# A change to a kernel

A Trainium2 kernel in raw Bass. Each change is traced through the code before it is run; then its result is given, and at the end why.

## The inputs

From the reference program:

~~~python
kernel_name = 'mk_adaln_d1_jaxref_r8_7c9596'
~~~

The reference program's inputs, by name, type and shape:

~~~text
L0_attn_x: float32 [4, 1024, 128]
L0_attn_W_q: float32 [128, 128]
L0_attn_W_k: float32 [128, 128]
L0_attn_W_v: float32 [128, 128]
L0_attn_W_o: float32 [128, 128]
L0_attn_gn_weight: float32 [128]
L0_attn_gn_bias: float32 [128]
L0_ffn_router_w: float32 [8, 128]
L0_ffn_router_b: float32 [8]
L0_ffn_w1: float32 [8, 512, 128]
L0_ffn_b1: float32 [8, 512]
L0_ffn_w2: float32 [8, 128, 512]
L0_ffn_b2: float32 [8, 128]
L0_ffn_ln_w: float32 [128]
L0_ffn_ln_b: float32 [128]
L0_c: float32 [4, 128]
L0_wmod: float32 [128, 768]
~~~

## The kernel

This version passes the check below. Parts that the changes do not touch are left out, as marked.

~~~python
from contextlib import ExitStack
import numpy as np
import concourse.bass as bass
from concourse import mybir
F32 = mybir.dt.float32
I32 = mybir.dt.int32
ACT = mybir.ActivationFunctionType
ALU = mybir.AluOpType
AX = mybir.AxisListType
P = 128
HEADS = 16
DH = P // HEADS
BATCHES = 4
SEQ = 1024
TILES = BATCHES * SEQ // P
TPB = SEQ // P
C = 64
CPT = P // C
GROUPS = 4
HPG = HEADS // GROUPS
EXPERTS = 8
FF = 512
FC = FF // P
TOKENS = TILES * P
TOP_K = 2
SLOTS = 256
NS = SLOTS // P
REGION = TOKENS + SLOTS
NOWHERE = 8 * TOKENS
ROW = P + 1
WIDE = 4
RING = 4
STEPS = -(-(TOP_K * TOKENS // SLOTS + EXPERTS - 1) // RING) * RING
EPS = 1e-5
EPS_FFN = 1e-12
def shape_constants():
    gamma = 1.0 - 2.0 ** (-5.0 - np.arange(HEADS, dtype=np.float64))
    head = np.arange(P) // DH
    j, i = np.arange(C)[:, None], np.arange(C)[None, :]
    decay = np.where(i >= j, gamma[:, None, None] ** np.maximum(i - j, 0), 0.0) / np.sqrt(DH)
    decay = np.tile(decay.transpose(1, 0, 2).reshape(C, HEADS * C), (CPT, 1))
    qdec = np.tile(gamma[head][:, None] ** (np.arange(C)[None, :] + 1) / np.sqrt(DH), (1, CPT))
    kdec = np.zeros((P, CPT, P))
    for c in range(CPT):
        kdec[c * C:(c + 1) * C, c] = gamma[head][None, :] ** (C - 1 - np.arange(C)[:, None])
    same = (head[:, None] == head[None, :]).astype(np.float64)
    n = np.arange(TILES * CPT)
    last = n % (TPB * CPT) == TPB * CPT - 1
    tables = {
        "ident": np.eye(P),
        "same_head": same,
        "head_mean": same / DH,
        "decay": decay,
        "qdec": qdec,
        "kdec": kdec.reshape(P, -1),
        "lane": (np.arange(P)[:, None] % 32 // DH == np.arange(HPG)[None, :]),
        "carry": np.where(last[None, :], 0.0, gamma[head][:, None] ** C),
        "keep": np.tile(1.0 - last[None, CPT - 1::CPT], (P, 1)),
        "before": (np.arange(P)[:, None] < np.arange(P)[None, :]),
        "ones": np.ones((P, P)),
        "region": np.tile(REGION * np.arange(EXPERTS)[None, :], (P, 1)),
        "token": np.arange(P)[:, None] + P * np.arange(TILES)[None, :],
        "rank": np.tile(np.arange(EXPERTS, 0, -1.0)[None, :], (P, 1)),
    }
    return {k: np.ascontiguousarray(v, np.float32) for k, v in tables.items()}
def plan_tables():
    e = np.arange(EXPERTS)
    tables = {
        "fill": np.tile(SLOTS * np.arange(TOKENS // SLOTS), EXPERTS),
        "upto": (e[None, :] <= e[:, None]).ravel(),
        "step": np.repeat(np.arange(STEPS), EXPERTS),
        "index": np.arange(STEPS),
        "start": REGION * e,
    }
    return {k: np.ascontiguousarray(v, np.float32) for k, v in tables.items()}
WEIGHTS = [("wqT", P), ("wkT", P), ("wvT", P), ("wkT2", P), ("woT", P), ("wmod", 6 * P), ("cT", BATCHES),
           ("gn_w", 1), ("gn_b", 1), ("rwT", EXPERTS), ("r_b", EXPERTS), ("ln_w", P), ("ln_b", P)]
EXPERT_COLS = FF + FC * P + FC + P
def offsets(widths):
    at, out = 0, {}
    for name, n in widths:
        out[name] = (at, at + n)
        at += n
    return out, at
def build(nc, x, weights, consts, experts, plan, out):
    const_at, const_cols = offsets([(k, v.shape[1]) for k, v in shape_constants().items()])
    weight_at, weight_cols = offsets(WEIGHTS)
    plan_at, plan_cols = offsets([(k, len(v)) for k, v in plan_tables().items()])
    dispatch = nc.dram_tensor("dispatch", (EXPERTS * REGION + SLOTS, ROW), F32).ap()
    returned = nc.dram_tensor("returned", (TOP_K * TOKENS, P), F32).ap()
    with ExitStack() as ctx:
        def sb(name, cols, parts=P, dtype=F32):
            return ctx.enter_context(nc.sbuf_tensor(name, [parts, cols], dtype))
        def sem(name):
            return ctx.enter_context(nc.semaphore(name))
        CONST = sb("CONST", const_cols)
        WGT = sb("WGT", weight_cols)
        def const(name):
            return CONST[:, const_at[name][0]:const_at[name][1]]
        def wgt(name):
            return WGT[:, weight_at[name][0]:weight_at[name][1]]
        X = sb("X", TILES * P)
        YT = sb("YT", TILES * P)
        ROWS = [sb(f"ROWS_{k}", TILES * ROW) for k in range(TOP_K)]
        CHOICE = sb("CHOICE", TOP_K * TILES)
# ... lines 106 to 116 left out
        MOD = sb("MOD", BATCHES * 4 * P)
        gate = sb("gate", 2 * BATCHES * P)
        WOG = sb("WOG", BATCHES * P)
        LNW, LNB = sb("LNW", BATCHES * P), sb("LNB", BATCHES * P)
# ... lines 121 to 124 left out
        hT = [sb(f"hT_{p}", P) for p in range(2)]
        qS = [sb(f"qS_{p}", P) for p in range(2)]
        Qm = [sb(f"Qm_{p}", HPG * P) for p in range(2)]
        KV = [sb(f"KV_{p}", 2 * P) for p in range(2)]
        Kd = [sb(f"Kd_{p}", CPT * P) for p in range(2)]
        Qd = [sb(f"Qd_{p}", P) for p in range(2)]
        PR = [sb(f"PR_{p}", HEADS * C) for p in range(2)]
        ySB = [sb(f"ySB_{p}", P) for p in range(2)]
        UM = sb("UM", CPT * P)
        STATE = [sb(f"STATE_{n}", P) for n in range(4)]
# ... lines 135 to 138 left out
        BE = TPB * EXPERTS
        route = sb("route", 4 * BE)
        CHOSEN = sb("CHOSEN", BE)
        CHOSEN_BEFORE = sb("CHOSEN_BEFORE", BE + EXPERTS)
        topv = sb("topv", 4 * TPB)
        slotf = sb("slotf", TOP_K * TPB)
        SLOT = sb("SLOT", TOP_K * TILES, dtype=I32)
        PLAN = sb("PLAN", plan_cols, 1)
        plan_w = sb("plan_w", 4 * EXPERTS + 2 * STEPS * EXPERTS + 4 * STEPS + EXPERTS * (TOKENS // SLOTS), 1)
        STEP_START = sb("STEP_START", STEPS, 1, I32)
        STEP_EXPERT = sb("STEP_EXPERT", STEPS, 1, I32)
        FILLED = sb("FILLED", EXPERTS, 1, I32)
        PADDING = sb("PADDING", NS * ROW)
        IN = [sb(f"IN_{r}", NS * ROW) for r in range(RING)]
        EW = [sb(f"EW_{r}", EXPERT_COLS) for r in range(RING)]
        DEST = [sb(f"DEST_{p}", NS, dtype=I32) for p in range(2)]
        INT = [sb(f"INT_{p}", SLOTS) for p in range(2)]
        HID = [sb(f"HID_{f}", SLOTS) for f in range(FC)]
        RES = [sb(f"RES_{p}", SLOTS) for p in range(2)]
        tick = sb("tick", 2)
        BACK = [sb(f"BACK_{p}", TOP_K * WIDE * P) for p in range(2)]
        fin = [sb(f"fin_{p}", WIDE * P) for p in range(2)]
        fstat = sb("fstat", TILES * 6)
        bank = [ctx.enter_context(nc.psum_tensor(f"bank{n}", [P, 512], F32)) for n in range(8)]
        TB, QB, KB, YB = bank[0], bank[1], bank[2], bank[3]
        SC = bank[4:8]
        x_loaded = [sem(f"x_loaded{b}") for b in range(BATCHES)]
        const_loaded, wgt_loaded = sem("const_loaded"), sem("wgt_loaded")
        dve_chain, act_step, pool_step, silu_ready = sem("dve_chain"), sem("act_step"), sem("pool_step"), sem("silu_ready")
# ... lines 168 to 170 left out
        h0_ready, h0T_ready, hT_ready = sem("h0_ready"), sem("h0T_ready"), sem("hT_ready")
        q_ready, kv_ready, qm_ready = sem("q_ready"), sem("kv_ready"), sem("qm_ready")
        kvs_ready, qd_ready = sem("kvs_ready"), sem("qd_ready")
        sc_ready, p_ready = sem("sc_ready"), sem("p_ready")
        u_ready, um_ready, s_ready = sem("u_ready"), sem("um_ready"), sem("s_ready")
        y_ready, ysb_ready, yT_ready, YT_ready = sem("y_ready"), sem("ysb_ready"), sem("yT_ready"), sem("YT_ready")
# ... lines 177 to 196 left out
        def need(eng, s, value):
            if isinstance(value, int) and value <= 0:
                return
            eng.wait_ge(s, value)
        def tile_loop(eng, step):
            step(0, 0)
            step(1, 1)
            with eng.Fori(1, TILES // 2 - 1) as pair:
                step(2 * pair, 0)
                step(2 * pair + 1, 1)
            step(TILES - 2, 0)
            step(TILES - 1, 1)
        def group_loop(eng, step):
            step(0, 0)
            step(1, 1)
            with eng.Fori(1, TILES // WIDE // 2 - 1) as pair:
                step(2 * pair, 0)
                step(2 * pair + 1, 1)
            step(TILES // WIDE - 2, 0)
            step(TILES // WIDE - 1, 1)
        def expert_loop(eng, step):
            for r in range(RING):
                step(r, r)
            with eng.Fori(1, STEPS // RING - 1) as turn:
                for r in range(RING):
                    step(RING * turn + r, r)
            for r in range(RING):
                step(STEPS - RING + r, r)
        def cols(tensor, t, n=P):
            return tensor[:, t * n:(t + 1) * n] if isinstance(t, int) else tensor[:, bass.ds(t * n, n)]
        def last_tile(t):
            return isinstance(t, int) and t == TILES - 1
        def first_tile(t):
            return isinstance(t, int) and t == 0
        @block.sync
        def _(sp):
            x_v = x.rearrange("b (n p) d -> p b n d", p=P)
            for b in range(BATCHES):
                sp.dma_start(X[:, b * SEQ:(b + 1) * SEQ].rearrange("p (n d) -> p n d", d=P), x_v[:, b])\
                  .then_inc(x_loaded[b], 16)
                if b == 0:
                    sp.dma_start(WGT[:, :], weights).then_inc(wgt_loaded, 16)
                    sp.dma_start(CONST[:, :], consts).then_inc(const_loaded, 16)
            sp.dma_start(PLAN[:, :], plan).then_inc(plan_loaded, 16)
            sp.wait_ge(plan_ready, 3)
            for e in range(EXPERTS):
                end = sp.value_load(FILLED[0:1, e:e + 1], min_val=e * REGION, max_val=e * REGION + TOKENS)
                sp.dma_start(dispatch[bass.ds(end, SLOTS), :].rearrange("(n p) d -> p n d", p=P),
                             PADDING[:, :].rearrange("p (n d) -> p n d", d=ROW)).then_inc(padded, 16)
            sp.dma_start(dispatch[EXPERTS * REGION:, :].rearrange("(n p) d -> p n d", p=P),
                         PADDING[:, :].rearrange("p (n d) -> p n d", d=ROW)).then_inc(padded, 16)
            sp.wait_ge(padded, 16 * (EXPERTS + 1))
            def load_weights(i, r):
                need(sp, res_ready, i - RING + 1)
                e = sp.value_load(cols(STEP_EXPERT, i, 1), min_val=0, max_val=EXPERTS - 1)
                sp.dma_start(EW[r][:, :], experts[bass.ds(e, 1)].rearrange("a p n -> p (a n)")).then_inc(ew_loaded[r], 16)
            def load_rows(i, r):
                start = sp.value_load(cols(STEP_START, i, 1), min_val=0, max_val=EXPERTS * REGION)
                sp.dma_start(IN[r][:, :].rearrange("p (n d) -> p n d", d=ROW),
                             dispatch[bass.ds(start, SLOTS), :].rearrange("(n p) d -> p n d", p=P))\
                  .then_inc(in_loaded[r], 16)
            def load_step(i, r):
                if not (isinstance(i, int) and i < RING):
                    load_weights(i, r)
                load_rows(i, r)
            for r in range(RING):
                load_weights(r, r)
            sp.wait_ge(scattered, 16 * TOP_K * TILES)
            expert_loop(sp, load_step)
            for p in range(2):
                sp.wait_ge(sent_back[p], 16 * NS * STEPS // 2)
            back_v = returned.rearrange("(k g n p) d -> g p k n d", k=TOP_K, n=WIDE, p=P)
            out_v = out.rearrange("b (g n p) d -> (b g) p n d", n=WIDE, p=P)
            def at_group(view, g):
                return view[g] if isinstance(g, int) else view[bass.ds(g, 1)]
            def load_back(g, p):
                need(sp, sum_b, WIDE * (g - 1))
                dst = BACK[p][:, :].rearrange("p (k n d) -> p k n d", k=TOP_K, d=P)
                for k in range(TOP_K):
                    src = back_v[g][:, k] if isinstance(g, int) else \
                        back_v[bass.ds(g, 1), :, k].rearrange("g p n d -> p (g n) d")
                    sp.dma_start(dst[:, k], src).then_inc(back_loaded[p], 16)
            def store(g, p):
                need(sp, fin_ready, g + 1)
                dst = out_v[g] if isinstance(g, int) else out_v[bass.ds(g, 1)].rearrange("g p n d -> p (g n) d")
                sp.dma_start(dst, fin[p][:, :].rearrange("p (n d) -> p n d", d=P)).then_inc(stored[p], 16)
            group_loop(sp, load_back)
            group_loop(sp, store)
            for p in range(2):
                sp.wait_ge(stored[p], 16 * TILES // WIDE // 2)
        @block.gpsimd
        def _(pool):
            nc.gpsimd.memset(minus_half[:, :], -0.5).then_inc(pool_step, 1)
            nc.gpsimd.memset(STATE[0][:, :], 0.0).then_inc(pool_step, 1)
            nc.gpsimd.memset(CHOSEN_BEFORE[:, :], 0.0).then_inc(pool_step, 1)
            nc.gpsimd.memset(tick[:, :], 0.0).then_inc(pool_step, 1)
            nc.gpsimd.memset(PADDING[:, :], 0.0).then_inc(pool_step, 1)
            pool.wait_ge(pool_step, 5)
            pad = PADDING[:, :].rearrange("p (n d) -> p n d", d=ROW)
            nc.gpsimd.memset(pad[:, :, P:ROW], float(NOWHERE)).then_inc(pool_step, 1)
            step = [0]
            def rsqrt(dst, src):
                step[0] += 1
                pool.wait_ge(var_ready, step[0])
                n = dst.shape[1]
                nc.gpsimd.tensor_tensor(dst, src, minus_half[:, 0:n], ALU.pow).then_inc(rstd_ready, 1)
            for b in range(BATCHES):
                rsqrt(rstd1[:, b * TPB:(b + 1) * TPB], var[:, b * TPB:(b + 1) * TPB])
            rsqrt(gsc[:, 0:BATCHES], gsc[:, BATCHES:2 * BATCHES])
            for b in range(BATCHES):
                at = slice(b * TPB, (b + 1) * TPB)
                rsqrt(rstd2[:, at], var[:, at])
            for b in range(BATCHES):
                pool.wait_ge(slot_ready, b + 1)
                pool.wait_ge(row_ready, 2 * TOP_K * (b + 1))
                for n in range(TPB):
                    t = b * TPB + n
                    for k in range(TOP_K):
                        at = (b * TOP_K + k) * TPB + n
                        nc.gpsimd.indirect_dma_start(
                            dispatch, bass.IndirectOffsetOnAxis(SLOT[:, at:at + 1], 0),
                            ROWS[k][:, t * ROW:(t + 1) * ROW], None).then_inc(scattered, 16)
            def send_back(i, r):
                p = r % 2
                need(pool, tick_done, i)
                need(pool, res_ready, i + 1)
                nc.gpsimd.tensor_tensor(tick[:, 0:1], tick[:, 1:2], tick[:, 1:2], ALU.add).then_inc(tick_done, 1)
                for n in range(NS):
                    nc.gpsimd.indirect_dma_start(
                        returned, bass.IndirectOffsetOnAxis(DEST[p][:, n:n + 1], 0),
                        RES[p][:, n * P:(n + 1) * P], None,
                        bounds_check=TOP_K * TOKENS - 1, oob_is_err=False).then_inc(sent_back[p], 16)
            expert_loop(pool, send_back)
            rsqrt(rstd1[:, :], var[:, :])
        @block.scalar
        def _(act):
            act.wait_ge(wgt_loaded, 16)
            nc.scalar.activation(silu[:, 0:BATCHES], wgt("cT"), ACT.Exp, scale=-1.0).then_inc(act_step, 1)
            def front(u, p):
                need(act, h0T_ready, u + 1)
                need(act, kv_ready, u - 1)
                nc.scalar.activation(hT[p][:, :], TB[:, 0:P], ACT.Identity, bias=cols(shiftT, u, 1),
                                     scale=cols(scaleT, u, 1)).then_inc(hT_ready, 1)
            def queries(u, p):
                need(act, q_ready, u + 1)
                need(act, qd_ready, u - 1)
                nc.scalar.activation(qS[p][:, :], QB[:, 0:P], ACT.Copy)
                need(act, sc_ready, 4 * (u - 1))
                for a in range(HPG):
                    dst = Qm[p][:, :].rearrange("q (c a i) -> q c a i", c=CPT, a=HPG)[:, :, a, :]
                    last = nc.scalar.activation(dst, QB[:, 0:P].rearrange("q (c i) -> q c i", c=CPT), ACT.Copy,
                                                scale=const("lane")[:, a:a + 1])
                last.then_inc(qm_ready, 1)
            def y_back(t):
                need(act, yT_ready, t + 1)
                nc.scalar.activation(cols(YT, t), TB[:, 0:P], ACT.Copy).then_inc(YT_ready, 1)
            def step(t, p):
                if not last_tile(t):
                    front(t + 1, 1 - p)
                if not first_tile(t):
                    y_back(t - 1)
                if not last_tile(t):
                    queries(t + 1, 1 - p)
            act.wait_ge(const_loaded, 16)
            act.wait_ge(mod_read, 2)
            front(0, 0)
            queries(0, 0)
            tile_loop(act, step)
            y_back(TILES - 1)
            act.wait_ge(gn_ready, 1)
            act.wait_ge(YT_ready, TILES)
            def norm_y(g, p):
                need(act, att_ready, g - 1)
                for n in range(WIDE):
                    t = g * WIDE + n
                    last = nc.scalar.activation(yn[p][:, n * P:(n + 1) * P], cols(YT, t), ACT.Identity,
                                                bias=cols(gb_t, t, 1), scale=cols(ga_t, t, 1))
                last.then_inc(yn_ready, 1)
            group_loop(act, norm_y)
            for b in range(BATCHES):
                for p in range(2):
                    g = 2 * b + p
                    act.wait_ge(h2T_ready, g + 1)
                    need(act, lg_ready, g - 1)
                    nc.scalar.activation(h2t[p][:, :], bank[2 + p][:, :], ACT.Copy).then_inc(h2t_ready, 1)
                    for k in range(TOP_K):
                        dst = ROWS[k][:, g * WIDE * ROW:(g + 1) * WIDE * ROW].rearrange("p (n d) -> p n d", d=ROW)
                        nc.scalar.activation(dst[:, :, 0:P], h2[p][:, :].rearrange("p (n d) -> p n d", d=P), ACT.Copy)\
                            .then_inc(row_ready, 1)
                act.wait_ge(exp_in, b + 1)
                nc.scalar.activation(topv[:, 3 * TPB:4 * TPB], topv[:, 2 * TPB:3 * TPB], ACT.Exp).then_inc(exp_out, 1)
            def gelu(i, r):
                for f in range(FC):
                    need(act, hid_ps, i * FC + f + 1)
                    if f == 0:
                        need(act, moe_ready, i)
                    nc.scalar.activation(HID[f][:, :], bank[f][:, 0:SLOTS], ACT.Gelu,
                                         bias=EW[r][:, FF + FC * P + f:FF + FC * P + f + 1]).then_inc(hid_ready, 1)
            expert_loop(act, gelu)
            act.wait_ge(last_ready, 1)
            def normalise_sum(g, p):
                need(act, fin_ready, g - 1)
                need(act, stored[p], (g - p) * 8)
                for n in range(WIDE):
                    t = g * WIDE + n
                    at = t * ROW
                    src = ROWS[0][:, at:at + P] if isinstance(t, int) else ROWS[0][:, bass.ds(at, P)]
                    last = nc.scalar.activation(fin[p][:, n * P:(n + 1) * P], src, ACT.Identity,
                                                bias=cols(mean1, t, 1), scale=cols(rstd1, t, 1))
                last.then_inc(fin_a, 1)
            group_loop(act, normalise_sum)
        @block.tensor
        def _(pe):
# ... lines 410 to 416 left out
            for b in range(BATCHES):
                mm(bank[b][:, :], cols(silu_bc, b), wgt("wmod")[:, 2 * P:6 * P],
                   start=True, stop=True).then_inc(mod_ready, 1)
            def transpose_in(u, p):
                need(pe, h0_ready, u + 1)
                need(pe, YT_ready, u - 2)
                if isinstance(u, int) and u == 1:
                    pe.wait_ge(hT_ready, 1)
                nc.tensor.transpose(TB[:, 0:P], h0[p][:, :], const("ident")).then_inc(h0T_ready, 1)
            def project(u, p):
                need(pe, hT_ready, u + 1)
                need(pe, qm_ready, u)
                mm(QB[:, 0:P], wgt("wqT"), hT[p][:, :], start=True, stop=True).then_inc(q_ready, 1)
                need(pe, kvs_ready, u)
                mm(KB[:, 0:P], wgt("wkT"), hT[p][:, :], start=True, stop=True)
                mm(KB[:, P:3 * P], hT[p][:, :], WGT[:, weight_at["wvT"][0]:weight_at["wkT2"][1]],
                   start=True, stop=True, skip_group_check=True).then_inc(kv_ready, 1)
            def scores(t, p):
                need(pe, qm_ready, t + 1)
                need(pe, kvs_ready, t + 1)
                for g in range(GROUPS):
                    need(pe, p_ready, GROUPS * (t - 1) + g + 1)
                    rows = slice(32 * g, 32 * g + 32)
                    for c in range(CPT):
                        last = mm(SC[g][c * C:(c + 1) * C, 0:HPG * C], KV[p][rows, c * C:(c + 1) * C],
                                  Qm[p][rows, c * HPG * C:(c + 1) * HPG * C], start=True, stop=True)
                    last.then_inc(sc_ready, 1)
            def y_transpose(t, p):
                need(pe, ysb_ready, t + 1)
                need(pe, hT_ready, min(t + 3, TILES) if isinstance(t, int) else t + 3)
                nc.tensor.transpose(TB[:, 0:P], ySB[p][:, :], const("ident")).then_inc(yT_ready, 1)
            def state_updates(t, p):
                need(pe, ysb_ready, t)
                for c in range(CPT):
                    last = mm(YB[:, (1 + c) * P:(2 + c) * P], Kd[p][:, c * P:(c + 1) * P], KV[p][:, P:2 * P],
                              start=True, stop=True, skip_group_check=True)
                last.then_inc(u_ready, 1)
            def outputs(t, p):
                need(pe, um_ready, 2 * t + 2)
                need(pe, qd_ready, t + 1)
                need(pe, p_ready, GROUPS * (t + 1))
                need(pe, s_ready, 2 * t + 1)
                for c in range(CPT):
                    mm(YB[c * C:(c + 1) * C, 0:P], Qd[p][:, c * C:(c + 1) * C], STATE[(2 * p + c) % 4][:, :],
                       start=True, stop=False, skip_group_check=True)
                for h in range(HEADS):
                    for c in range(CPT):
                        rows = slice(c * C, (c + 1) * C)
                        last = mm(YB[rows, h * DH:(h + 1) * DH], PR[p][rows, h * C:(h + 1) * C],
                                  KV[p][rows, P + h * DH:P + (h + 1) * DH], start=False, stop=True,
                                  skip_group_check=True)
                last.then_inc(y_ready, 1)
            def step(t, p):
                if not last_tile(t):
                    transpose_in(t + 1, 1 - p)
                scores(t, p)
                if not first_tile(t):
                    y_transpose(t - 1, 1 - p)
                if not last_tile(t):
                    project(t + 1, 1 - p)
                state_updates(t, p)
                outputs(t, p)
            pe.wait_ge(const_loaded, 16)
            pe.wait_ge(mod_read, 2 + BATCHES)
            transpose_in(0, 0)
            project(0, 0)
            pe.wait_ge(pool_step, 6)
            tile_loop(pe, step)
            y_transpose(TILES - 1, 1)
            pe.wait_ge(gmean_ready, 1)
            mm(bank[4][:, 0:2 * BATCHES], const("head_mean"), gn[:, :], start=True, stop=True).then_inc(gmean_ready, 1)
            def attend(g, p):
                need(pe, yn_ready, g + 1)
                need(pe, x2_ready, g - 1)
                b = g // 2
                for n in range(WIDE):
                    last = mm(bank[p][:, n * P:(n + 1) * P], yn[p][:, n * P:(n + 1) * P], cols(WOG, b), start=True,
                              stop=True, skip_group_check=True)
                last.then_inc(att_ready, 1)
# ... lines 496 to 504 left out
                        last = nc.tensor.transpose(bank[2 + p][:, at], h2[p][:, at], const("ident"))
# ... lines 506 to 523 left out
            def transpose_rows(r):
                for n in range(NS):
                    last = nc.tensor.transpose(bank[4 + r % 2][:, n * P:(n + 1) * P], IN[r][:, n * ROW:n * ROW + P],
                                               const("ident"))
                last.then_inc(inT_ps, 1)
            def expert_step(i, r):
                p = r % 2
                for f in range(FC):
                    if f == 0:
                        need(pe, inT_ready, i + 1)
                    need(pe, hid_ready, (i - 1) * FC + f + 1)
                    mm(bank[f][:, 0:SLOTS], EW[r][:, f * P:(f + 1) * P], INT[p][:, :], start=True, stop=True)\
                        .then_inc(hid_ps, 1)
# ... lines 537 to 547 left out
            def loaded(s, r, turn):
                pe.wait_ge(s[r], 16 * (turn + 1))
            def ring_round(turn, last):
                for r in range(RING):
                    i = RING * turn + r
                    loaded(ew_loaded, r, turn)
                    expert_step(i, r)
                    if not (last and r == RING - 1):
                        rn = (r + 1) % RING
                        loaded(in_loaded, rn, turn + (r == RING - 1))
                        transpose_rows(rn)
                    second_layer(i, r)
# ... lines 560 to 566 left out
        def _(dve):
            v = nc.vector
            chain = [0]
            def link(ins):
                chain[0] += 1
                ins.then_inc(dve_chain, 1)
                dve.wait_ge(dve_chain, chain[0])
            def moments(stats, mean, variance, tmp, eps):
                s = stats.rearrange("p (t s) -> p t s", s=6)
                link(v.tensor_tensor(tmp, s[:, :, 1], s[:, :, 4], ALU.subtract))
                link(v.tensor_tensor(mean, s[:, :, 1], s[:, :, 4], ALU.add))
                link(v.tensor_scalar(mean, mean, 0.5, None, ALU.mult))
                link(v.tensor_tensor(tmp, tmp, tmp, ALU.mult))
                link(v.tensor_tensor(variance, s[:, :, 2], s[:, :, 5], ALU.add))
                link(v.tensor_scalar(variance, variance, 1.0 / P, eps, ALU.mult, ALU.add))
                v.scalar_tensor_tensor(out=variance, in0=tmp, scalar=0.25, in1=variance, op0=ALU.mult,
                                       op1=ALU.add).then_inc(var_ready, 1)
            def per_batch(ap):
                return ap.unsqueeze(2).broadcast_to((P, BATCHES, TPB))
# ... lines 586 to 611 left out
            def clamp_gate(k):
                g = mod[:, :, k, :]
                hi = gate[:, BATCHES * P:].rearrange("p (b d) -> p b d", b=BATCHES)
                link(v.scalar_tensor_tensor(out=hi, in0=g, scalar=-1.0, in1=g, op0=ALU.mult, op1=ALU.max))
                link(v.tensor_scalar(hi, hi, 0.25, None, ALU.max))
                link(v.tensor_scalar(three(gate), g, 0.0, 2.0, ALU.is_ge, ALU.mult))
                link(v.scalar_tensor_tensor(out=gate[:, 0:BATCHES * P], in0=gate[:, 0:BATCHES * P], scalar=-1.0,
                                            in1=gate[:, BATCHES * P:], op0=ALU.add, op1=ALU.mult))
# ... lines 620 to 624 left out
            link(v.tensor_scalar(mod[:, :, 2, :], mod[:, :, 2, :], 1.0, None, ALU.add))
            def normalise(u, p):
                need(dve, h0T_ready, u - 1)
                v.tensor_scalar(h0[p][:, :], cols(X, u), cols(mean1, u, 1), cols(rstd1, u, 1), ALU.subtract,
                                ALU.mult).then_inc(h0_ready, 1)
            def keys_values(u, p):
                need(dve, y_ready, u - 1)
                need(dve, kv_ready, u + 1)
                v.tensor_copy(KV[p][:, :], KB[:, 0:2 * P])
                v.tensor_tensor(Kd[p][:, :].rearrange("q (c d) -> q c d", c=CPT),
                                KB[:, 2 * P:3 * P].unsqueeze(1).broadcast_to((P, CPT, P)),
                                const("kdec").rearrange("q (c d) -> q c d", c=CPT), ALU.mult).then_inc(kvs_ready, 1)
                need(dve, qm_ready, u + 1)
                v.tensor_tensor(Qd[p][:, :], qS[p][:, :], const("qdec"), ALU.mult).then_inc(qd_ready, 1)
            def mask(t, p):
                for g in range(GROUPS):
                    need(dve, sc_ready, GROUPS * t + g + 1)
                    at = slice(g * HPG * C, (g + 1) * HPG * C)
                    v.tensor_tensor(PR[p][:, at], SC[g][:, 0:HPG * C], const("decay")[:, at], ALU.mult)\
                     .then_inc(p_ready, 1)
            def y_out(t, p):
                need(dve, yT_ready, t - 1)
                need(dve, y_ready, t + 1)
                v.tensor_copy(ySB[p][:, :], YB[:, 0:P]).then_inc(ysb_ready, 1)
            def states(t, p):
                need(dve, u_ready, t + 1)
                v.tensor_tensor(UM[:, 0:P], YB[:, P:2 * P], const("same_head"), ALU.mult).then_inc(um_ready, 1)
                v.scalar_tensor_tensor(out=UM[:, P:2 * P], in0=YB[:, 2 * P:3 * P], scalar=cols(const("keep"), t, 1),
                                       in1=const("same_head"), op0=ALU.mult, op1=ALU.mult).then_inc(um_ready, 1)
                for c in range(CPT):
                    if c == 0:
                        need(dve, um_ready, 2 * t + 2)
                    else:
                        need(dve, s_ready, 2 * t + 1)
                    v.scalar_tensor_tensor(out=STATE[(2 * p + c + 1) % 4][:, :], in0=STATE[(2 * p + c) % 4][:, :],
                                           scalar=cols(const("carry"), 2 * t + c, 1), in1=UM[:, c * P:(c + 1) * P],
                                           op0=ALU.mult, op1=ALU.add).then_inc(s_ready, 1)
            def y_stats(t):
                v.bn_stats(cols(ystat, t, 6), cols(YT, t)).then_inc(ystat_ready, 1)
            def step(t, p):
                if not last_tile(t):
                    normalise(t + 1, 1 - p)
                if not first_tile(t):
                    y_out(t - 1, 1 - p)
                mask(t, p)
                if not first_tile(t):
                    need(dve, YT_ready, t)
                if not last_tile(t):
                    keys_values(t + 1, 1 - p)
                if not first_tile(t):
                    y_stats(t - 1)
                need(dve, s_ready, 2 * t)
                states(t, p)
            dve.wait_ge(rstd_ready, BATCHES)
            dve.wait_ge(pool_step, 6)
            normalise(0, 0)
            keys_values(0, 0)
            tile_loop(dve, step)
            y_out(TILES - 1, 1)
            dve.wait_ge(YT_ready, TILES)
            y_stats(TILES - 1)
            dve.wait_ge(ystat_ready, TILES)
# ... lines 687 to 751 left out
            def first_of_largest(logits, value, onehot):
                link(v.tensor_reduce(value, logits, AX.X, ALU.max))
                link(v.tensor_tensor(onehot, logits, wide(value), ALU.is_equal))
                link(v.tensor_tensor(onehot, onehot, over(const("rank")), ALU.mult))
                link(v.tensor_reduce(per_tile(2), onehot, AX.X, ALU.max))
                link(v.tensor_tensor(onehot, over(const("rank")), wide(per_tile(2)), ALU.is_equal))
# ... lines 758 to 809 left out
            FS = TOKENS // SLOTS
# ... lines 811 to 838 left out
            def take_rows(r):
                p = r % 2
                v.tensor_copy(INT[p][:, :], bank[4 + p][:, 0:SLOTS]).then_inc(inT_ready, 1)
# ... lines 842 to 851 left out
            def c_step(i, r):
                if not (isinstance(i, int) and i == STEPS - 1):
                    need(dve, inT_ps, i + 2)
                    need(dve, hid_ps, FC * i)
                    take_rows((r + 1) % RING)
                take_dest(i, r)
# ... lines 858 to 860 left out
            def row(t):
                at = t * ROW
                return ROWS[0][:, at:at + P] if isinstance(t, int) else ROWS[0][:, bass.ds(at, P)]
# ... lines 864 to 877 left out
            def sums_stats(g):
                for n in range(WIDE):
                    t = g * WIDE + n
                    v.bn_stats(cols(fstat, t, 6), row(t)).then_inc(fstat_ready, 1)
# ... lines 882 to 889 left out
            def finish(g, p):
                b = g // 2
                need(dve, fin_a, g + 1)
                v.tensor_tensor(four(fin[p][:, :]), four(fin[p][:, :]), all4(cols(LNW, b)), ALU.mult).then_inc(fin_b, 1)
                need(dve, fin_b, g + 1)
                y = YT[:, g * WIDE * P:(g + 1) * WIDE * P] if isinstance(g, int) else \
                    YT[:, bass.ds(g * (WIDE * P), WIDE * P)]
                v.tensor_tensor(fin[p][:, :], fin[p][:, :], y, ALU.add).then_inc(fin_ready, 1)
            group_loop(dve, finish)
def kernel(**inputs):
    import concourse.bacc as _bacc
    from concourse.bass_utils import run_bass_kernel_spmd as _run
    def arr(name):
        return np.ascontiguousarray(inputs[name])
    def rows(name):
        return np.tile(arr(name)[None, :], (P, 1))
# ... lines 906 to 927 left out
    args = [nc.dram_tensor(k, a.shape, mybir.dt.from_np(a.dtype), kind="ExternalInput").ap() for k, a in arrays.items()]
    args.append(nc.dram_tensor("out", arrays["x"].shape, F32, kind="ExternalOutput").ap())
# ... lines 930 to 932 left out
~~~

## The check

Each version is built for the chip and then run in the instruction-level simulator with its race detector on. The run must end, and the outputs must be finite and agree with the reference within bounds. A version can fail by a data race, a semaphore race, a deadlock, NaN or inf, wrong values, a read of memory that it has not written, or a refusal by the build. The simulator fills memory that was never written with NaN and refuses most reads of bytes that still belong to an earlier tile.

## Change 1, to the kernel above

~~~diff
--- before.py
+++ after.py
@@ -14,10 +14,9 @@
 SEQ = 1024
 TILES = BATCHES * SEQ // P
 TPB = SEQ // P
-C = 64
-CPT = P // C
 GROUPS = 4
 HPG = HEADS // GROUPS
+LANE = 32 + DH
 EXPERTS = 8
 FF = 512
 FC = FF // P
@@ -36,26 +35,20 @@
 def shape_constants():
     gamma = 1.0 - 2.0 ** (-5.0 - np.arange(HEADS, dtype=np.float64))
     head = np.arange(P) // DH
-    j, i = np.arange(C)[:, None], np.arange(C)[None, :]
+    j, i = np.arange(P)[:, None], np.arange(P)[None, :]
     decay = np.where(i >= j, gamma[:, None, None] ** np.maximum(i - j, 0), 0.0) / np.sqrt(DH)
-    decay = np.tile(decay.transpose(1, 0, 2).reshape(C, HEADS * C), (CPT, 1))
-    qdec = np.tile(gamma[head][:, None] ** (np.arange(C)[None, :] + 1) / np.sqrt(DH), (1, CPT))
-    kdec = np.zeros((P, CPT, P))
-    for c in range(CPT):
-        kdec[c * C:(c + 1) * C, c] = gamma[head][None, :] ** (C - 1 - np.arange(C)[:, None])
-    same = (head[:, None] == head[None, :]).astype(np.float64)
-    n = np.arange(TILES * CPT)
-    last = n % (TPB * CPT) == TPB * CPT - 1
+    decay = decay.transpose(1, 0, 2).reshape(P, HEADS * P)
+    last = np.arange(TILES) % TPB == TPB - 1
     tables = {
         "ident": np.eye(P),
-        "same_head": same,
-        "head_mean": same / DH,
+        "same_head": (head[:, None] == head[None, :]),
+        "head_mean": (head[:, None] == head[None, :]) / DH,
         "decay": decay,
-        "qdec": qdec,
-        "kdec": kdec.reshape(P, -1),
-        "lane": (np.arange(P)[:, None] % 32 // DH == np.arange(HPG)[None, :]),
-        "carry": np.where(last[None, :], 0.0, gamma[head][:, None] ** C),
-        "keep": np.tile(1.0 - last[None, CPT - 1::CPT], (P, 1)),
+        "qdec": gamma[head][:, None] ** (i + 1) / np.sqrt(DH),
+        "kdec": gamma[head][None, :] ** (P - 1 - j),
+        "of_head": (head[:, None] == np.arange(HEADS)[None, :]),
+        "carry": np.where(last[None, :], 0.0, gamma[head][:, None] ** P),
+        "keep": np.tile(1.0 - last[None, :], (P, 1)),
         "before": (np.arange(P)[:, None] < np.arange(P)[None, :]),
         "ones": np.ones((P, P)),
         "region": np.tile(REGION * np.arange(EXPERTS)[None, :], (P, 1)),
@@ -123,15 +116,14 @@
         ga_t, gb_t = sb("gn_scale", TILES), sb("gn_shift", TILES)
         h0 = [sb(f"h0_{p}", P) for p in range(2)]
         hT = [sb(f"hT_{p}", P) for p in range(2)]
-        qS = [sb(f"qS_{p}", P) for p in range(2)]
-        Qm = [sb(f"Qm_{p}", HPG * P) for p in range(2)]
-        KV = [sb(f"KV_{p}", 2 * P) for p in range(2)]
-        Kd = [sb(f"Kd_{p}", CPT * P) for p in range(2)]
+        QK = [sb(f"QK_{p}", 2 * P) for p in range(2)]
+        Qm = [sb(f"Qm_{p}", HEADS * P) for p in range(2)]
         Qd = [sb(f"Qd_{p}", P) for p in range(2)]
-        PR = [sb(f"PR_{p}", HEADS * C) for p in range(2)]
-        ySB = [sb(f"ySB_{p}", P) for p in range(2)]
-        UM = sb("UM", CPT * P)
-        STATE = [sb(f"STATE_{n}", P) for n in range(4)]
+        V = [sb(f"V_{p}", GROUPS * HPG * LANE) for p in range(2)]
+        Kd = [sb(f"Kd_{p}", P) for p in range(2)]
+        PR = [sb(f"PR_{p}", HEADS * P) for p in range(2)]
+        UM = sb("UM", P)
+        STATE = [sb(f"STATE_{p}", P) for p in range(2)]
         yn = [sb(f"yn_{g}", WIDE * P) for g in range(2)]
         hn = [sb(f"hn_{g}", WIDE * P) for g in range(2)]
         h2 = [sb(f"h2_{g}", WIDE * P) for g in range(2)]
@@ -156,8 +148,8 @@
         HID = [sb(f"HID_{f}", SLOTS) for f in range(FC)]
         RES = [sb(f"RES_{p}", SLOTS) for p in range(2)]
         tick = sb("tick", 2)
-        BACK = [sb(f"BACK_{p}", TOP_K * WIDE * P) for p in range(2)]
-        fin = [sb(f"fin_{p}", WIDE * P) for p in range(2)]
+        BACK = [PR[p][:, 0:TOP_K * WIDE * P] for p in range(2)]
+        fin = [Qm[p][:, 0:WIDE * P] for p in range(2)]
         fstat = sb("fstat", TILES * 6)
         bank = [ctx.enter_context(nc.psum_tensor(f"bank{n}", [P, 512], F32)) for n in range(8)]
         TB, QB, KB, YB = bank[0], bank[1], bank[2], bank[3]
@@ -169,11 +161,11 @@
         var_ready, rstd_ready = sem("var_ready"), sem("rstd_ready")
         mod_ready, mod_read = sem("mod_ready"), sem("mod_read")
         h0_ready, h0T_ready, hT_ready = sem("h0_ready"), sem("h0T_ready"), sem("hT_ready")
-        q_ready, kv_ready, qm_ready = sem("q_ready"), sem("kv_ready"), sem("qm_ready")
+        qk_ps, qk_ready, kv_ready, qm_ready = sem("qk_ps"), sem("qk_ready"), sem("kv_ready"), sem("qm_ready")
         kvs_ready, qd_ready = sem("kvs_ready"), sem("qd_ready")
         sc_ready, p_ready = sem("sc_ready"), sem("p_ready")
         u_ready, um_ready, s_ready = sem("u_ready"), sem("um_ready"), sem("s_ready")
-        y_ready, ysb_ready, yT_ready, YT_ready = sem("y_ready"), sem("ysb_ready"), sem("yT_ready"), sem("YT_ready")
+        y_ready, YT_ready = sem("y_ready"), sem("YT_ready")
         ystat_ready = sem("ystat_ready")
         gmean_ready, gn_ready = sem("gmean_ready"), sem("gn_ready")
         yn_ready, att_ready, x2_ready = sem("yn_ready"), sem("att_ready"), sem("x2_ready")
@@ -226,8 +218,8 @@
             return tensor[:, t * n:(t + 1) * n] if isinstance(t, int) else tensor[:, bass.ds(t * n, n)]
         def last_tile(t):
             return isinstance(t, int) and t == TILES - 1
-        def first_tile(t):
-            return isinstance(t, int) and t == 0
+        def near_end(t):
+            return isinstance(t, int) and t >= TILES - 2
         @block.sync
         def _(sp):
             x_v = x.rearrange("b (n p) d -> p b n d", p=P)
@@ -292,6 +284,8 @@
             nc.gpsimd.memset(tick[:, :], 0.0).then_inc(pool_step, 1)
             nc.gpsimd.memset(PADDING[:, :], 0.0).then_inc(pool_step, 1)
             pool.wait_ge(pool_step, 5)
+            for p in range(2):
+                nc.gpsimd.memset(V[p][:, :], 0.0).then_inc(pool_step, 1)
             pad = PADDING[:, :].rearrange("p (n d) -> p n d", d=ROW)
             nc.gpsimd.memset(pad[:, :, P:ROW], float(NOWHERE)).then_inc(pool_step, 1)
             step = [0]
@@ -302,6 +296,21 @@
                 nc.gpsimd.tensor_tensor(dst, src, minus_half[:, 0:n], ALU.pow).then_inc(rstd_ready, 1)
             for b in range(BATCHES):
                 rsqrt(rstd1[:, b * TPB:(b + 1) * TPB], var[:, b * TPB:(b + 1) * TPB])
+            def queries(u, p):
+                need(pool, qk_ready, u + 1)
+                need(pool, sc_ready, GROUPS * (u - 1))
+                nc.gpsimd.tensor_tensor(Qm[p][:, :].rearrange("p (h i) -> p h i", i=P),
+                                        QK[p][:, 0:P].unsqueeze(1).broadcast_to((P, HEADS, P)),
+                                        const("of_head").unsqueeze(2).broadcast_to((P, HEADS, P)),
+                                        ALU.mult).then_inc(qm_ready, 1)
+                need(pool, y_ready, u - 1)
+                nc.gpsimd.tensor_tensor(Qd[p][:, :], QK[p][:, 0:P], const("qdec"), ALU.mult).then_inc(qd_ready, 1)
+            def a_step(t, p):
+                if not last_tile(t):
+                    queries(t + 1, 1 - p)
+            pool.wait_ge(const_loaded, 16)
+            queries(0, 0)
+            tile_loop(pool, a_step)
             rsqrt(gsc[:, 0:BATCHES], gsc[:, BATCHES:2 * BATCHES])
             for b in range(BATCHES):
                 at = slice(b * TPB, (b + 1) * TPB)
@@ -337,32 +346,26 @@
                 need(act, kv_ready, u - 1)
                 nc.scalar.activation(hT[p][:, :], TB[:, 0:P], ACT.Identity, bias=cols(shiftT, u, 1),
                                      scale=cols(scaleT, u, 1)).then_inc(hT_ready, 1)
-            def queries(u, p):
-                need(act, q_ready, u + 1)
+            def queries_keys(u, p):
+                need(act, qk_ps, u + 1)
+                need(act, sc_ready, GROUPS * (u - 1))
                 need(act, qd_ready, u - 1)
-                nc.scalar.activation(qS[p][:, :], QB[:, 0:P], ACT.Copy)
-                need(act, sc_ready, 4 * (u - 1))
-                for a in range(HPG):
-                    dst = Qm[p][:, :].rearrange("q (c a i) -> q c a i", c=CPT, a=HPG)[:, :, a, :]
-                    last = nc.scalar.activation(dst, QB[:, 0:P].rearrange("q (c i) -> q c i", c=CPT), ACT.Copy,
-                                                scale=const("lane")[:, a:a + 1])
-                last.then_inc(qm_ready, 1)
+                nc.scalar.activation(QK[p][:, :], QB[:, 0:2 * P], ACT.Copy).then_inc(qk_ready, 1)
             def y_back(t):
-                need(act, yT_ready, t + 1)
-                nc.scalar.activation(cols(YT, t), TB[:, 0:P], ACT.Copy).then_inc(YT_ready, 1)
+                need(act, y_ready, t + 1)
+                nc.scalar.activation(cols(YT, t), YB[:, 0:P], ACT.Copy).then_inc(YT_ready, 1)
             def step(t, p):
                 if not last_tile(t):
-                    front(t + 1, 1 - p)
-                if not first_tile(t):
-                    y_back(t - 1)
-                if not last_tile(t):
-                    queries(t + 1, 1 - p)
+                    queries_keys(t + 1, 1 - p)
+                if not near_end(t):
+                    front(t + 2, p)
+                y_back(t)
             act.wait_ge(const_loaded, 16)
             act.wait_ge(mod_read, 2)
             front(0, 0)
-            queries(0, 0)
+            front(1, 1)
+            queries_keys(0, 0)
             tile_loop(act, step)
-            y_back(TILES - 1)
             act.wait_ge(gn_ready, 1)
             act.wait_ge(YT_ready, TILES)
             def norm_y(g, p):
@@ -419,70 +422,57 @@
                    start=True, stop=True).then_inc(mod_ready, 1)
             def transpose_in(u, p):
                 need(pe, h0_ready, u + 1)
-                need(pe, YT_ready, u - 2)
-                if isinstance(u, int) and u == 1:
-                    pe.wait_ge(hT_ready, 1)
+                need(pe, hT_ready, u)
                 nc.tensor.transpose(TB[:, 0:P], h0[p][:, :], const("ident")).then_inc(h0T_ready, 1)
             def project(u, p):
                 need(pe, hT_ready, u + 1)
-                need(pe, qm_ready, u)
-                mm(QB[:, 0:P], wgt("wqT"), hT[p][:, :], start=True, stop=True).then_inc(q_ready, 1)
+                need(pe, qk_ready, u)
+                mm(QB[:, 0:P], wgt("wqT"), hT[p][:, :], start=True, stop=True)
+                mm(QB[:, P:2 * P], wgt("wkT"), hT[p][:, :], start=True, stop=True, skip_group_check=True)\
+                    .then_inc(qk_ps, 1)
                 need(pe, kvs_ready, u)
-                mm(KB[:, 0:P], wgt("wkT"), hT[p][:, :], start=True, stop=True)
-                mm(KB[:, P:3 * P], hT[p][:, :], WGT[:, weight_at["wvT"][0]:weight_at["wkT2"][1]],
+                need(pe, um_ready, u - 1)
+                mm(KB[:, 0:2 * P], hT[p][:, :], WGT[:, weight_at["wvT"][0]:weight_at["wkT2"][1]],
                    start=True, stop=True, skip_group_check=True).then_inc(kv_ready, 1)
             def scores(t, p):
                 need(pe, qm_ready, t + 1)
-                need(pe, kvs_ready, t + 1)
                 for g in range(GROUPS):
                     need(pe, p_ready, GROUPS * (t - 1) + g + 1)
-                    rows = slice(32 * g, 32 * g + 32)
-                    for c in range(CPT):
-                        last = mm(SC[g][c * C:(c + 1) * C, 0:HPG * C], KV[p][rows, c * C:(c + 1) * C],
-                                  Qm[p][rows, c * HPG * C:(c + 1) * HPG * C], start=True, stop=True)
-                    last.then_inc(sc_ready, 1)
-            def y_transpose(t, p):
-                need(pe, ysb_ready, t + 1)
-                need(pe, hT_ready, min(t + 3, TILES) if isinstance(t, int) else t + 3)
-                nc.tensor.transpose(TB[:, 0:P], ySB[p][:, :], const("ident")).then_inc(yT_ready, 1)
-            def state_updates(t, p):
-                need(pe, ysb_ready, t)
-                for c in range(CPT):
-                    last = mm(YB[:, (1 + c) * P:(2 + c) * P], Kd[p][:, c * P:(c + 1) * P], KV[p][:, P:2 * P],
-                              start=True, stop=True, skip_group_check=True)
-                last.then_inc(u_ready, 1)
+                    mm(SC[g][:, :], QK[p][:, P:2 * P], Qm[p][:, g * HPG * P:(g + 1) * HPG * P], start=True,
+                       stop=True).then_inc(sc_ready, 1)
+            def state_update(t, p):
+                need(pe, kvs_ready, min(t + 2, TILES) if isinstance(t, int) else t + 2)
+                need(pe, um_ready, t)
+                values = V[p][:, :].rearrange("p (h c) -> p h c", c=LANE)[:, :, 0:DH]
+                mm(KB[:, 2 * P:3 * P], Kd[p][:, :], values, start=True, stop=True, skip_group_check=True)\
+                    .then_inc(u_ready, 1)
             def outputs(t, p):
-                need(pe, um_ready, 2 * t + 2)
+                need(pe, YT_ready, t)
                 need(pe, qd_ready, t + 1)
+                need(pe, s_ready, t)
+                mm(YB[:, 0:P], STATE[p][:, :], Qd[p][:, :], start=True, stop=False, skip_group_check=True)
                 need(pe, p_ready, GROUPS * (t + 1))
-                need(pe, s_ready, 2 * t + 1)
-                for c in range(CPT):
-                    mm(YB[c * C:(c + 1) * C, 0:P], Qd[p][:, c * C:(c + 1) * C], STATE[(2 * p + c) % 4][:, :],
-                       start=True, stop=False, skip_group_check=True)
-                for h in range(HEADS):
-                    for c in range(CPT):
-                        rows = slice(c * C, (c + 1) * C)
-                        last = mm(YB[rows, h * DH:(h + 1) * DH], PR[p][rows, h * C:(h + 1) * C],
-                                  KV[p][rows, P + h * DH:P + (h + 1) * DH], start=False, stop=True,
-                                  skip_group_check=True)
+                for a in range(HPG):
+                    for g in range(GROUPS):
+                        at, h = g * HPG * LANE + 32 * a, g * HPG + a
+                        last = mm(YB[32 * g:32 * (g + 1), 0:P], V[p][:, at:at + 32], PR[p][:, h * P:(h + 1) * P],
+                                  start=False, stop=(a == HPG - 1), skip_group_check=True)
                 last.then_inc(y_ready, 1)
             def step(t, p):
                 if not last_tile(t):
-                    transpose_in(t + 1, 1 - p)
+                    project(t + 1, 1 - p)
                 scores(t, p)
-                if not first_tile(t):
-                    y_transpose(t - 1, 1 - p)
-                if not last_tile(t):
-                    project(t + 1, 1 - p)
-                state_updates(t, p)
+                if not near_end(t):
+                    transpose_in(t + 2, p)
+                state_update(t, p)
                 outputs(t, p)
             pe.wait_ge(const_loaded, 16)
             pe.wait_ge(mod_read, 2 + BATCHES)
             transpose_in(0, 0)
+            transpose_in(1, 1)
             project(0, 0)
-            pe.wait_ge(pool_step, 6)
+            pe.wait_ge(pool_step, 8)
             tile_loop(pe, step)
-            y_transpose(TILES - 1, 1)
             pe.wait_ge(gmean_ready, 1)
             mm(bank[4][:, 0:2 * BATCHES], const("head_mean"), gn[:, :], start=True, stop=True).then_inc(gmean_ready, 1)
             def attend(g, p):
@@ -630,57 +620,43 @@
             def keys_values(u, p):
                 need(dve, y_ready, u - 1)
                 need(dve, kv_ready, u + 1)
-                v.tensor_copy(KV[p][:, :], KB[:, 0:2 * P])
-                v.tensor_tensor(Kd[p][:, :].rearrange("q (c d) -> q c d", c=CPT),
-                                KB[:, 2 * P:3 * P].unsqueeze(1).broadcast_to((P, CPT, P)),
-                                const("kdec").rearrange("q (c d) -> q c d", c=CPT), ALU.mult).then_inc(kvs_ready, 1)
-                need(dve, qm_ready, u + 1)
-                v.tensor_tensor(Qd[p][:, :], qS[p][:, :], const("qdec"), ALU.mult).then_inc(qd_ready, 1)
+                v.tensor_copy(V[p][:, :].rearrange("p (h c) -> p h c", c=LANE)[:, :, 0:DH],
+                              KB[:, 0:P].rearrange("p (h d) -> p h d", d=DH))
+                v.tensor_tensor(Kd[p][:, :], KB[:, P:2 * P], const("kdec"), ALU.mult).then_inc(kvs_ready, 1)
             def mask(t, p):
                 for g in range(GROUPS):
                     need(dve, sc_ready, GROUPS * t + g + 1)
-                    at = slice(g * HPG * C, (g + 1) * HPG * C)
-                    v.tensor_tensor(PR[p][:, at], SC[g][:, 0:HPG * C], const("decay")[:, at], ALU.mult)\
-                     .then_inc(p_ready, 1)
-            def y_out(t, p):
-                need(dve, yT_ready, t - 1)
-                need(dve, y_ready, t + 1)
-                v.tensor_copy(ySB[p][:, :], YB[:, 0:P]).then_inc(ysb_ready, 1)
-            def states(t, p):
+                    if g == 0:
+                        need(dve, y_ready, t - 1)
+                    at = slice(g * HPG * P, (g + 1) * HPG * P)
+                    v.tensor_tensor(PR[p][:, at], SC[g][:, :], const("decay")[:, at], ALU.mult).then_inc(p_ready, 1)
+            def state(t, p):
                 need(dve, u_ready, t + 1)
-                v.tensor_tensor(UM[:, 0:P], YB[:, P:2 * P], const("same_head"), ALU.mult).then_inc(um_ready, 1)
-                v.scalar_tensor_tensor(out=UM[:, P:2 * P], in0=YB[:, 2 * P:3 * P], scalar=cols(const("keep"), t, 1),
+                need(dve, s_ready, t)
+                v.scalar_tensor_tensor(out=UM[:, :], in0=KB[:, 2 * P:3 * P], scalar=cols(const("keep"), t, 1),
                                        in1=const("same_head"), op0=ALU.mult, op1=ALU.mult).then_inc(um_ready, 1)
-                for c in range(CPT):
-                    if c == 0:
-                        need(dve, um_ready, 2 * t + 2)
-                    else:
-                        need(dve, s_ready, 2 * t + 1)
-                    v.scalar_tensor_tensor(out=STATE[(2 * p + c + 1) % 4][:, :], in0=STATE[(2 * p + c) % 4][:, :],
-                                           scalar=cols(const("carry"), 2 * t + c, 1), in1=UM[:, c * P:(c + 1) * P],
-                                           op0=ALU.mult, op1=ALU.add).then_inc(s_ready, 1)
+                need(dve, um_ready, t + 1)
+                need(dve, y_ready, t)
+                v.scalar_tensor_tensor(out=STATE[1 - p][:, :], in0=STATE[p][:, :], scalar=cols(const("carry"), t, 1),
+                                       in1=UM[:, :], op0=ALU.mult, op1=ALU.add).then_inc(s_ready, 1)
             def y_stats(t):
                 v.bn_stats(cols(ystat, t, 6), cols(YT, t)).then_inc(ystat_ready, 1)
             def step(t, p):
                 if not last_tile(t):
-                    normalise(t + 1, 1 - p)
-                if not first_tile(t):
-                    y_out(t - 1, 1 - p)
+                    keys_values(t + 1, 1 - p)
+                if not near_end(t):
+                    normalise(t + 2, p)
+                need(dve, YT_ready, t)
                 mask(t, p)
-                if not first_tile(t):
-                    need(dve, YT_ready, t)
-                if not last_tile(t):
-                    keys_values(t + 1, 1 - p)
-                if not first_tile(t):
+                if not (isinstance(t, int) and t == 0):
                     y_stats(t - 1)
-                need(dve, s_ready, 2 * t)
-                states(t, p)
+                state(t, p)
             dve.wait_ge(rstd_ready, BATCHES)
-            dve.wait_ge(pool_step, 6)
+            dve.wait_ge(pool_step, 8)
             normalise(0, 0)
+            normalise(1, 1)
             keys_values(0, 0)
             tile_loop(dve, step)
-            y_out(TILES - 1, 1)
             dve.wait_ge(YT_ready, TILES)
             y_stats(TILES - 1)
             dve.wait_ge(ystat_ready, TILES)
~~~

### Trace

1. Hunks in order.
- Constants: `C`, `CPT` go; `LANE = 32 + DH` = 40.
- Tables: `decay` is [128, 2048]; `qdec` and `kdec` are [128, 128]; `of_head` is [128, 16] in place of `lane`; `carry` and `keep` have 32 columns.
- Buffers: `QK` 2x256, `Qm` 2x2048, `V` 2x640, `Kd` 2x128, `PR` 2x2048, `UM` 128, `STATE` 2x128; `qS`, `KV`, `ySB` go. `BACK` views `PR`, `fin` views `Qm`.
- Semaphores: `qk_ps`, `qk_ready` come in; `q_ready`, `ysb_ready`, `yT_ready` go.
- `near_end` replaces `first_tile`.
- Pool: two memsets of `V`, then a tile loop making `Qm` and `Qd`.
- ACT: `queries_keys` reads bank 1; `y_back` reads bank 3; `front` runs two tiles ahead.
- PE: new `project`, `scores`, `state_update`, `outputs`; `y_transpose` goes.
- DVE: new `keys_values`, `mask`, `state`; `y_out` goes.

2. Does the lane trick select the right values? Head a of group g sits at 160g + 40a, width 8. `V[p][:, at:at + 32]` starts at 160g + 32a, so the head is at offset 8a. For a=3 the slice covers 96..127 of the group: head 2 is at 80..87, head 3 at 120..127. For a=0 it covers 0..31, and head 1 starts at 40. Only one head is inside each slice, landing on partition 32g + 8a + d. The largest end is 480+96+32 = 608, inside 640.

3. Who writes the other 24 columns? Pool memsets `V` whole. `pool_step` gets 5+2+1 = 8 increments, and both PE and DVE `wait_ge(pool_step, 8)` before use. DVE later rewrites only columns 0:8 of each lane, so the zeros stay.

4. Mathematics. Scores are K^T (kdim, j) against masked Q (kdim, (h,i)), giving [j, (h,i)]; `decay` is transposed to (j, h, i). `STATE` as stationary and `Qd` as moving give [v, i], the orientation that YT needs. `kdec` uses 127-j, `carry` gamma^128, `qdec` i+1. At t=7, 15, 23, 31 both `keep` and `carry` are zero, so the next batch starts at zero. `STATE[0]` is memset; `STATE[1]` is first written by `state(0,0)`, and `outputs(1)` waits `s_ready` 1. The slice `wvT`..`wkT2` puts V in KB 0:128 and K in 128:256, as `keys_values` reads them.

5. PSUM flags. The start=True matmul covers all partitions of YB columns 0:128; the sixteen following use start=False on quadrants at 0/32/64/96. The Trainium skill's PSUM page says the first clears and sets bits and the rest add where set. No other group is open in bank 3 now. Banks 1 and 2 hold only complete single matmuls, so a later clear loses nothing. Score outputs are 512 fp32, one bank.

6. Bank 2 (KB) collisions. `project(t+1)` waits `kvs_ready` t+1 and `um_ready` t: both DVE readers of the bank so far, `keys_values(t)` and `state(t-1)`, are done. `state_update(t)` waits `kvs_ready` min(t+2, 32), so `keys_values(t+1)` has left the bank. At t=0: kvs 2; t=29: 31; t=30 and 31: 32. Could PE overwrite 256:384 while `state` reads? The next writer waits `um_ready`. Closed.

7. Banks 0, 1, 3, 4..7. `transpose_in(u)` waits `hT_ready` u, ACT's read of u-1. `project(u)` waits `qk_ready` u. `outputs(t)` waits `YT_ready` t, and ACT alone reads bank 3. `scores` waits `p_ready` 4(t-1)+g+1. The setup matmuls' banks are released by `mod_read` 2+BATCHES.

8. SBUF reuse, tile u against u-2.
- `hT`: `kv_ready` u-1, after all three uses in project(u-2).
- `h0`: `h0T_ready` u-1.
- `QK`: `sc_ready` 4(u-1) covers the K read and, through `qm_ready`, Pool's Qm read; `qd_ready` u-1 covers the second Pool read.
- `Qm`: `sc_ready` 4(u-1). `Qd`: `y_ready` u-1.
- `V`, `Kd`: `y_ready` u-1; TensorE completes matmuls in order, so `state_update` is covered too.
- `PR`: `y_ready` t-1 at g=0.
- `UM`: written after `s_ready` t, read after `um_ready` t+1.
- `STATE[1-p]`: read by outputs(t-1), freed by `y_ready` t.
- `YT`: `y_stats(t-1)` follows the wait `YT_ready` t.
The V copy has no increment, yet it precedes Kd's multiply on DVE, which the skill's VectorE and PSUM pages describe as strict FIFO with a pipe flush between ops; PE waits on the latter's increment.

9. Deadlock? Start: normalise(0), (1); PE transposes 0; ACT front(0) gives `hT_ready` 1; PE transposes 1; ACT front(1) gives 2; PE project(0); ACT queries_keys(0); Pool Qm(0), Qd(0); DVE keys_values(0). Trip 0: project(1) needs hT 2, qk 1, kvs 1. scores(0) needs qm 1. transpose_in(2) needs h0 3, which `normalise(2)` gives after keys_values(1), which needs only kv 2. Then kvs 2, u 1, mask(0), y 1, y_back(0).
Middle trip t=10: project(11) needs hT 12 (ACT trip 9), um 10 (DVE trip 9). DVE waits y 10, kv 12, YT 10; y_back(9) follows front(11), whose transpose is in PE trip 9. ACT queries_keys(11) needs qk_ps 12, sc 40, qd 10. Pool needs y 10. All point to earlier work.
End: t=29 prepares 31; 30 and 31 skip by `near_end`. `YT_ready` reaches 32 without the removed trailing calls, and `ystat_ready` reaches 32.

10. Pool operands are all in SBUF, so GpSimd can reach them. Tables are read after `const_loaded` 16. The Pool's `rsqrt` for the group norm comes after its loop, and DVE asks for it only after its own. GpSimd's cores reading another core's partitions is not at issue: no new Pool op reads a new Pool output.

11. `fin` and `BACK`: is Qm or PR still live? `load_back` follows all `sent_back`, which follow `res_ready`, hence PE's expert work, long after outputs(31). ACT writes `fin` after `last_ready`. Widths 1024 and 512 fit in 2048. Slicing a view again is legal as `wgt("wmod")[:, 2 * P:6 * P]` is.

12. Space. Growth: CONST 2196 to 3072, loop and tail buffers 8704 to 10880, so +3052 columns, 12,208 bytes. The visible buffers, with h2t taken at 1024, total 51,702 columns = 206,808 bytes against about 208 KiB. That leaves about 1,500 columns for statistics and `silu_bc` in omitted lines: perhaps 512 + about 900. Tight, but the total cannot be formed.

13. `values` is a [128, 16, 8] moving operand with step 40 against a flat 128-column output. The element counts match; one partition dim and two free dims are expressible. Whether the omitted `mm` helper compares shapes is unseen. The omitted parts of `router` and `kernel` give no printed fault.

14. Weighing: no ordering, bank or value fault is found. The riskiest new access is `state_update`'s write to KB 256:384 beside DVE's reads of that bank, closed by `need(pe, kvs_ready, min(t + 2, TILES) ...)` and `need(pe, um_ready, t)`. The remaining doubt is the SBUF total, then the operand shape. A pass is expected.

Verdict before the run: it passes the check (chance of passing: 80 in 100).

### Result

The version passed the check.

## Why change 1 passed

A near version failed with a data race:

~~~text
PsumBankConflict: PSUM bank conflict (core 0): PE WRITE(bank2) and the earlier DVE READ(bank2) both use PSUM bank 2, partitions 0-31, and nothing orders them: the earlier instruction is DVE instruction #393 and engine PE is only synchronized with DVE instructions through #391.
[cut]
~~~

From that version to this one:

~~~diff
--- before.py
+++ after.py
@@ -443,4 +443,5 @@
             def state_update(t, p):
                 need(pe, kvs_ready, min(t + 2, TILES) if isinstance(t, int) else t + 2)
+                need(pe, um_ready, t)
                 values = V[p][:, :].rearrange("p (h c) -> p h c", c=LANE)[:, :, 0:DH]
                 mm(KB[:, 2 * P:3 * P], Kd[p][:, :], values, start=True, stop=True, skip_group_check=True)\
~~~

The easiest place to break is bank 2 on the last tile. `state_update(t)` writes `KB[:, 2 * P:3 * P]`, which DVE's `state(t - 1)` has just read.

DVE runs `state(t - 1)` before `keys_values(t + 1)`. For t up to 30, `kvs_ready` t+2 therefore already implies that the read is over. At t=31, `min(t + 2, TILES)` gives 32, reached by `keys_values(31)` in trip 30, before `state(30)` reads the bank. `scores(31)` orders PE only behind `mask(30)`, at `p_ready` 124. The line `need(pe, um_ready, t)` waits for 31, the increment on the read in `state(30)`.

The near version lacks exactly that line. Its message reports a PE write against an earlier DVE read in bank 2, with PE synchronized through #391 and the read at #393. Likely these are the last `mask(30)` instruction and the `UM` read of `state(30)`, with `y_stats(29)` between; the message names no tile.

The rule comes from the message: accesses by two engines to one bank and the same partitions must be ordered. The Trainium skill's PSUM page says likewise per bank and 32-partition quadrant, and that hardware does not arbitrate. A chip run of either version is not run.

The trace in hindsight. The forecast was right. Step 6 decided it: it asked whether PE could overwrite 256:384 while `state` reads, and closed this with `um_ready`. It listed kvs 32 for both t=30 and t=31 but did not say that only at t=31 does `kvs_ready` stop covering `state(t - 1)`. The recount gives 3,052 columns of growth, 12,208 bytes, and 51,702 columns, 206,808 bytes, as stated. Step 12 guessed the omitted buffers and step 13 left the `mm` helper unseen; the pass settles both for the build and simulator.

To carry over. When a wait's target is clamped at the last trip of a software-pipelined loop, recheck which earlier accesses on that engine the clamped value still covers. Here the clamp dropped the PSUM read that the unclamped count had covered through DVE's program order.
